# A change to a kernel

A Trainium2 kernel in raw Bass. Each change is traced through the code before it is run; then its result is given, and at the end why.

## The inputs

From the reference program:

~~~python
kernel_name = 'mk_flamingo_gated_d1_seqx_r4_e969a6'
~~~

The reference program's inputs, by name, type and shape:

~~~text
x: float32 [4, 512, 256]
ctx_1024: float32 [4, 512, 256]
g_xattn: float32 [1]
g_ffn: float32 [1]
L0_xattn_igate_w: float32 [8, 768]
L0_xattn_igate_b: float32 [8]
L0_xattn_fgate_w: float32 [8, 768]
L0_xattn_fgate_b: float32 [8]
L0_xattn_ln_scale: float32 [256]
L0_ffn_gate_w: float32 [8, 256]
L0_ffn_lb_bias: float32 [8]
L0_ffn_w1: float32 [8, 256, 256]
L0_ffn_w2: float32 [8, 256, 256]
L0_ffn_cfc: float32 [256, 256]
L0_ffn_cproj: float32 [256, 256]
~~~

## The kernel

This version passes the check below. Parts that the changes do not touch are left out, as marked.

~~~python
from contextlib import ExitStack
import numpy as np
# ... lines 3 to 8 stand in the diff
AX = mybir.AxisListType
P = 128
B, S, D = 4, 512, 256
NH, DH = 8, 32
C = S // P
KC = D // P
NBH = B * NH
HG = NH // 4
DV = DH + 1
GV = 4 * DV
E = 8
NE = E + 1
# ... lines 21 to 31 stand in the diff
            return es.enter_context(nc.sbuf_tensor(name, shape, dt))
        def sem(name):
            return es.enter_context(nc.semaphore(name))
        x_all = sb("x_all", [P, B, C, D])
# ... lines 36 to 42 stand in the diff
        w_stage = sb("w_stage", [P, 3, 2, KC, D])
        xT = qT2[:].rearrange("p t b k s -> p (t b k s)").bitcast(F32).rearrange("p (b k s) -> p b k s", b=B, k=KC)
# ... lines 45 to 50 stand in the diff
        pick3 = sb("pick3", [96, NBH], BF16)
        is_head = sb("is_head", [NBH, 4])
        head_rows = sb("head_rows", [NBH, P])
        is_group = sb("is_group", [NBH, B * HG])
# ... lines 55 to 58 left out
        before = sb("before", [P, E, E])
        consts = sb("consts", [P, D + E + 2])
        tanhs = sb("tanhs", [P, 2])
# ... lines 62 to 67 left out
        route = sb("route", [P, KC, E])
# ... lines 69 to 87 left out
        rs2 = sb("rs2", [P, 2, C])
        nb2 = sb("nb2", [P, 2, C])
        minus1 = sb("minus1", [P, C])
        k_wt = sb("k_wt", [P, C - 1, D])
        d_sb = sb("d_sb", [P, 2, S])
        p_sb = sb("p_sb", [P, PS, S])
# ... lines 94 to 98 left out
        h_n = sb("h_n", [P, C, D])
        zeros_c = h_n[:, 0].bitcast(BF16)
        lo_rows = p_sb[0:NBH, 0:2]
        relu_z = q_tok[:, :, :, :].rearrange("p a c d -> p a (c d)").rearrange("p a (h s) -> p a h s", h=KC)
        values = vaug[:].rearrange("p b c h d -> p (b c h d)")
# ... lines 104 to 117 stand in the diff
        l_ctx = [sem(f"l_ctx{b}") for b in range(B)]
        l_w = [sem(f"l_w{i}") for i in range(3)]
        l_gate, l_bias, l_consts, l_route = sem("l_gate"), sem("l_bias"), sem("l_consts"), sem("l_route")
        stored = sem("stored")
        g_step = sem("g_step")
        ident_ok, const_ok, ones_ok = sem("ident_ok"), sem("const_ok"), sem("ones_ok")
        before_ok = sem("before_ok")
        tanh_ok, gain_ok = sem("tanh_ok"), sem("gain_ok")
        pad_ok = sem("pad_ok")
        v_step = sem("v_step")
# ... lines 128 to 141 left out
        k_wt_ok, d_ok, exp_ok, qk_ok, p_ok, pv_ok = (
            sem(n) for n in ("k_wt_ok", "d_ok", "exp_ok", "qk_ok", "p_ok", "pv_ok"))
        local_ok, masked_ok, carry_ok, state_ok, inter_ok, scaled_ok, comb_ok = (
            sem(n) for n in ("local_ok", "masked_ok", "carry_ok", "state_ok", "inter_ok", "scaled_ok", "comb_ok"))
        n0_ok, n1_ok, n2_ok, n3_ok, hn_ok, stA_ok, mvA_ok, varA_ok, rsA_ok, hl_ok, gained_ok, x1_ok = (
            sem(n) for n in ("n0_ok", "n1_ok", "n2_ok", "n3_ok", "hn_ok", "stA_ok", "mvA_ok", "varA_ok", "rsA_ok", "hl_ok", "gained_ok", "x1_ok"))
# ... lines 148 to 158 stand in the diff
            def load_x(b):
                sp.dma_start(x_all[:, b], x[b].rearrange("(c p) d -> p c d", p=P)).then_inc(l_x[b], 16)
            def load_kT(b):
                sp.dma_start(kT_stage[:, b], ctxT[b].rearrange("(k p) s -> p k s", p=P)).then_inc(l_kT[b], 16)
# ... lines 163 to 196 left out
            with sp.Fori(2, B) as b:
                next_group(b, 0)
                for i in range(3):
                    if i == 2:
# ... lines 201 to 208 stand in the diff
        def _(gp):
            g = nc.gpsimd
            g.memset(ident[:], 0.0).then_inc(g_step, 1)
            gp.wait_ge(g_step, 1)
            g.affine_select(out=ident[:], in_=ident[:], compare_op=ALU.not_equal, fill=1.0, base=0,
                            pattern=[[-1, P]], channel_multiplier=1).then_inc(ident_ok, 1)
# ... lines 215 to 293 left out
            def add_residual(t):
                for half in range(2):
# ... lines 296 to 298 left out
                    g.tensor_tensor(h_n[:, at], h_n[:, at], ln_gain[:].unsqueeze(1).to_broadcast([P, 2, D]),
                                    ALU.mult).then_inc(gained_ok, 1)
                    gp.wait_ge(gained_ok, n)
                    g.tensor_tensor(x_all[:, t, at].rearrange("p c d -> p (c d)"),
                                    x_all[:, t, at].rearrange("p c d -> p (c d)"),
# ... lines 304 to 310 stand in the diff
                e = 3 * (b - 1) + i
                gp.wait_ge(w_hi_ok, e + 1)
                g.tensor_tensor(w_lo[:, e].rearrange("p a k d -> p (a k d)"),
                                w_stage[:, i].rearrange("p a k d -> p (a k d)"),
                                w_hi[:, e].rearrange("p a k d -> p (a k d)"), ALU.subtract).then_inc(w_ok, 1)
            gp.wait_ge(ex_ok, 1)
            gp.wait_ge(l_ctx[0], 16 * C)
            weigh_keys(0)
            g.memset(before[:], 1.0).then_inc(g_step, 1)
# ... lines 320 to 325 stand in the diff
            gp.wait_ge(mid_ok, 1)
            gp.wait_ge(l_ctx[1], 16 * C)
            weigh_keys(1)
            for b in range(1, B):
# ... lines 330 to 334 left out
                if b + 1 < B:
                    gp.wait_ge(l_ctx[b + 1], 16 * C)
# ... lines 337 to 364 stand in the diff
            def transpose_q(b):
                if b >= 2:
                    pe.wait_ge(q_lo_ok, KC * (b - 1))
                pe.wait_ge(q_ok, b + 1)
                for k in range(KC):
                    for c in range(C):
                        last = nc.tensor.transpose(bank[2 + 2 * (b % 2) + k][:, c * P:(c + 1) * P],
# ... lines 372 to 480 left out
            with pe.Fori(1, B) as b:
                batch(b, False)
            def transpose_x(b):
                lo = 2 * (b % 2)
                pe.wait_ge(xn_ok, b + 1)
# ... lines 486 to 565 stand in the diff
            act.wait_ge(l_consts, 16)
            s.activation(tanhs[:], consts[:, D + E:D + E + 2], ACT.Tanh).then_inc(tanh_ok, 1)
            s.preload_act_table_set("natural_log_exp_and_others")
            def normalise(to, data, rs, nb, done, chunks=range(C)):
                for c in chunks:
                    last = s.activation(to[:, c, :], data[:, c, :], ACT.Identity, bias=nb[:, c:c + 1], scale=rs[:, c:c + 1])
                if done is not None:
                    last.then_inc(done, 1)
# ... lines 574 to 625 left out
            def state_high(b, hg):
# ... lines 627 to 630 left out
                s.activation(state2[:, 0, hg], state[:, hg], ACT.Copy).then_inc(state_hi_ok, 1)
            def normaliseA(t, half):
                if half == 0:
                    act.wait_ge(rsA_ok, t + 1)
                normalise(h_n[:], h_n[:], rs2[:, 0], nb2[:, 0], hl_ok, (2 * half, 2 * half + 1))
# ... lines 636 to 642 stand in the diff
                    if j % 4 == 1:
                        state_high(b, j // 4)
                    if before and j in (0, 2, 4):
# ... lines 646 to 651 stand in the diff
            batch(1, 1)
            with act.Fori(2, B) as b:
                batch(b, 2)
            def copy_x(b):
                lo = 2 * (b % 2)
                for k in range(KC):
# ... lines 658 to 701 stand in the diff
            steps = [0]
            def step(ins):
                steps[0] += 1
                ins.then_inc(v_step, 1)
                dve.wait_ge(v_step, steps[0])
# ... lines 707 to 806 left out
            def group_combine(b, hg):
                n = b * HG + hg
                dve.wait_ge(inter_ok, n + 1)
                v.tensor_tensor(carried[:].rearrange("p c (h d) -> p c h d", h=4),
                                bank[6][:, 0:(C - 1) * GV].rearrange("p (c h d) -> p c h d", c=C - 1, h=4),
                                ex[:, 1:C, bass.ds(NBH + n * 4, 4)].unsqueeze(3).to_broadcast([P, C - 1, 4, DV]),
                                ALU.mult).then_inc(scaled_ok, 1)
                dve.wait_ge(pv_ok, (n + 1) * 4)
                h4 = h_sum[:, :, hg * 4:hg * 4 + 4, :].rearrange("p c h d -> p c (h d)")
                v.tensor_copy(h4[:, 0], bank[4][:, 0:GV])
                dve.wait_ge(scaled_ok, n + 1)
                v.tensor_tensor(h4[:, 1], bank[4][:, GV:2 * GV], carried[:, 0], ALU.add)
                v.tensor_tensor(h4[:, 2:4], bank[5][:, 0:2 * GV].rearrange("p (c g) -> p c g", c=2),
                                carried[:, 1:3], ALU.add).then_inc(comb_ok, 1)
# ... lines 821 to 895 left out
            with dve.Fori(2, B) as b:
                batch(b, 2)
            def low_x(b):
                lo = 2 * (b % 2)
                for k in range(KC):
# ... lines 901 to 947 stand in the diff
                    at = slice(2 * half, 2 * half + 2)
                    dve.wait_ge(hl_ok, 2 * t + half + 1)
                    step(v.tensor_tensor(h_n[:, at], h_n[:, at], ln_gain[:].unsqueeze(1).to_broadcast([P, 2, D]), ALU.mult))
# ... lines 951 to 1000 stand in the diff
    from concourse.bass_utils import run_bass_kernel_spmd
# ... lines 1002 to 1004 left out
    up = np.concatenate([halves(a(L0_ffn_cfc)[None]), halves(a(L0_ffn_w1))], 1)
    down = np.concatenate([halves(a(L0_ffn_cproj)[None]), halves(a(L0_ffn_w2))], 1)
    gates = np.concatenate([a(L0_xattn_igate_w), a(L0_xattn_fgate_w)], 0)
    arrays = {
# ... lines 1009 to 1013 left out
        "gate_b": np.stack([np.tile(a(L0_xattn_igate_b), B), np.tile(a(L0_xattn_fgate_b), B)], 1),
        "row": np.concatenate([a(L0_xattn_ln_scale), a(L0_ffn_lb_bias), a(g_xattn), a(g_ffn)])[None],
        "route_w": a(L0_ffn_gate_w).T.reshape(KC, P, E).transpose(1, 0, 2),
    }
    arrays = {n: np.ascontiguousarray(v) for n, v in arrays.items()}
# ... lines 1019 to 1024 stand in the diff
~~~

## The check

Each version is built for the chip and then run in the instruction-level simulator with its race detector on. The run must end, and the outputs must be finite and agree with the reference within bounds. A version can fail by a data race, a semaphore race, a deadlock, NaN or inf, wrong values, a read of memory that it has not written, or a refusal by the build. The simulator fills memory that was never written with NaN and refuses most reads of bytes that still belong to an earlier tile.

## Change 1, to the kernel above

~~~diff
--- before.py
+++ after.py
@@ -3,6 +3,8 @@
 import concourse.bass as bass
 from concourse import mybir
 F32 = mybir.dt.float32
+I32 = mybir.dt.int32
+U32 = mybir.dt.uint32
 BF16 = mybir.dt.bfloat16
 ALU = mybir.AluOpType
 ACT = mybir.ActivationFunctionType
@@ -21,11 +23,20 @@
 PS = 4
 LAG = 2
 MIXED = 3
+T = B * S
+UNIT = 256
+HALF = UNIT // P
+BLOCKS = T // UNIT + 1
+REGION = BLOCKS * UNIT
+NU = (2 * T + E * (UNIT - 1)) // UNIT
+ROW = D + 2
+XB, YB = 4, 3
+NOWHERE = 1 << 20
 LN_EPS, EPS, W_EPS = 1e-5, 1e-6, 1e-6
 SCALE = float(DH) ** -0.5
 NEG = -1e30
 LOWEST = -3.0e38
-def gated_block(nc, x, ctx, ctxT, experts, gate_w, gate_b, row, route_w, out):
+def gated_block(nc, x, ctx, ctxT, experts, gate_w, gate_b, row, route_w, xs, ys, out):
     es = ExitStack()
     with es:
         def sb(name, shape, dt=F32):
@@ -36,7 +47,7 @@
         qT2 = sb("qT2", [P, 2, B, KC, S], BF16)
         kT2 = sb("kT2", [P, 2, B, KC, S], BF16)
         q_pad = sb("q_pad", [P, 2, NH, S], BF16)
-        xn = sb("xn", [P, B, C, D])
+        img01 = sb("img01", [P, 2, C, 2, ROW])
         vaug = sb("vaug", [P, B, C, NH, DV])
         w_hi = sb("w_hi", [P, NE, 2, KC, D], BF16)
         w_lo = sb("w_lo", [P, NE, 2, KC, D], BF16)
@@ -45,6 +56,12 @@
         xT_hi, xT_lo = kT2[:, 0], kT2[:, 1]
         kT_stage = w_hi[:].rearrange("p e a k d -> p (e a k d)").bitcast(F32)[:, 0:B * KC * S]\
             .rearrange("p (b k s) -> p b k s", b=B, k=KC)
+        img2 = q_pad[:].rearrange("p t h s -> p (t h s)").bitcast(F32)[:, 0:C * 2 * ROW]\
+            .rearrange("p (c k d) -> p c k d", c=C, k=2)
+        img3 = w_stage[:].rearrange("p i a k d -> p (i a k d)")[:, 0:C * 2 * ROW]\
+            .rearrange("p (c k d) -> p c k d", c=C, k=2)
+        def img(b):
+            return img01[:, b] if not isinstance(b, int) or b < 2 else (img2, img3)[b - 2]
         ident = sb("ident", [P, P])
         ident_b = sb("ident_b", [P, P], BF16)
         mask = sb("mask", [P, C, P], BF16)
@@ -104,14 +121,49 @@
         sq = values[:, 0:KC * S].rearrange("p (h s) -> p h s", h=KC)
         sq_hi, sq_lo = (values[:, i * KC * S:(i + 1) * KC * S].bitcast(BF16)
                         .rearrange("p (t h s) -> p t h s", t=2, h=KC) for i in (1, 2))
-        logits = sb("logits", [P, B * C, E])
-        biased = sb("biased", [P, B * C, E])
-        lead, tied = (t[:, 0:2].rearrange("p a s -> p (a s)").rearrange("p (t n) -> p t n", t=B * C)
-                          for t in (d_sb, p_sb))
-        rank = sb("rank", [P, B * C, E])
-        probs = sb("probs", [P, B * C, E])
-        total = sb("total", [P, B * C])
-        weight = sb("weight", [P, B * C, NE])
+        unit_z, unit_sq = relu_z[:, :, 0], sq
+        unit_hi, unit_lo = (t[:, :, 0].rearrange("p u (h s) -> p u h s", h=KC) for t in (sq_hi, sq_lo))
+        y_sb = p_sb[:].rearrange("p a s -> p (a s)")[:, 0:YB * HALF * D].rearrange("p (u j d) -> p u j d", u=YB, j=HALF)
+        x_in = img01[:].rearrange("p b c k d -> p (b c k d)")[:, 0:XB * HALF * ROW].rearrange("p (u j d) -> p u j d", u=XB, j=HALF)
+        xu = q_pad[:].rearrange("p t h s -> p (t h s)")[:, 2 * C * 2 * ROW:][:, 0:4 * KC * UNIT]\
+            .rearrange("p (u t k s) -> p u t k s", u=2, t=2, k=KC)
+        y_tok = [t[:].rearrange("p t b k s -> p (t b k s)").bitcast(F32)
+                 .rearrange("p (b c k d) -> p b c k d", b=2, c=C, k=2) for t in (qT2, kT2)]
+        ltri = sb("ltri", [P, P], BF16)
+        ones_b = sb("ones_b", [P, P], BF16)
+        fill = sb("fill", [P, ROW])
+        logits = sb("logits", [P, B, C, E])
+        probs = sb("probs", [P, B, C, E])
+        biased = sb("biased", [P, C, E])
+        lead, tied = (t[:, 0:1].rearrange("p a s -> p (a s)")[:, at:at + C * E * E].rearrange("p (t n) -> p t n", t=C)
+                      for t, at in ((d_sb, 0), (d_sb, C * E * E)))
+        rank = sb("rank", [P, C, E])
+        chosen = sb("chosen", [P, C, E], BF16)
+        onehot = sb("onehot", [P, 2, C, E])
+        picked = sb("picked", [P, 2, C, E])
+        prob_k = sb("prob_k", [P, 2, C])
+        total = sb("total", [P, C])
+        pos = sb("pos", [P, C, E])
+        slot = sb("slot", [P, B, 2, C], I32)
+        base = sb("base", [P, E])
+        first_row = sb("first_row", [P, E])
+        first_row_i = sb("first_row_i", [P, E], I32)
+        multiples = sb("multiples", [P, E])
+        multiples_i = sb("multiples_i", [P, E], I32)
+        unit_no = sb("unit_no", [P, NU])
+        unit_no_i = sb("unit_no_i", [P, NU], I32)
+        count = sb("count", [1, E])
+        over = sb("over", [1, E, E])
+        n_units = sb("n_units", [1, E])
+        zeros8 = sb("zeros8", [1, E])
+        unit_end = sb("unit_end", [1, E])
+        jump = sb("jump", [1, E])
+        passed = d_sb[0:1, 1, 0:NU * E].rearrange("p (u e) -> p u e", u=NU)
+        n_passed = sb("n_passed", [1, NU])
+        block_of = sb("block_of", [1, NU])
+        tail_tab = sb("tail_tab", [1, E], I32)
+        block_tab = sb("block_tab", [1, 24], I32)
+        expert_tab = sb("expert_tab", [1, 24], I32)
         bank = [es.enter_context(nc.psum_tensor(f"bank{i}", [P, 512], F32)) for i in range(8)]
         l_x = [sem(f"l_x{b}") for b in range(B)]
         l_kT = [sem(f"l_kT{b}") for b in range(B)]
@@ -148,11 +200,19 @@
         stB_ok, mvB_ok, varB_ok, rsB_ok, xn_ok = (sem(n) for n in ("stB_ok", "mvB_ok", "varB_ok", "rsB_ok", "xn_ok"))
         w_hi_ok, w_ok = sem("w_hi_ok"), sem("w_ok")
         xT_psum, xT_hi_ok, xT_f_ok, xT_lo_ok = sem("xT_psum"), sem("xT_hi_ok"), sem("xT_f_ok"), sem("xT_lo_ok")
-        biased_ok, lead_ok = sem("biased_ok"), sem("lead_ok")
-        logit_psum, logit_ok, sel_exp_ok = (
-            sem(n) for n in ("logit_psum", "logit_ok", "sel_exp_ok"))
+        logit_psum, logit_ok, sel_exp_ok = (sem(n) for n in ("logit_psum", "logit_ok", "sel_exp_ok"))
+        chosen_ok, pos_psum, pos_free, slot_ok = (sem(n) for n in ("chosen_ok", "pos_psum", "pos_free", "slot_ok"))
+        route_const, fill_ok, row_ok, table_ok = (sem(n) for n in ("route_const", "fill_ok", "row_ok", "table_ok"))
         up_ok, relu_ok, hi_ok, sq_ok, lo_ok, down_ok, acc_ok = (
             sem(n) for n in ("up_ok", "relu_ok", "hi_ok", "sq_ok", "lo_ok", "down_ok", "acc_ok"))
+        sent, filled = sem("sent"), sem("filled")
+        l_unit = [sem(f"l_unit{i}") for i in range(XB)]
+        u_x, u_hi, u_lo, u_up, u_relu, u_sq_hi, u_sq, u_sq_lo, u_down = (
+            sem(n) for n in ("u_x", "u_hi", "u_lo", "u_up", "u_relu", "u_sq_hi", "u_sq", "u_sq_lo", "u_down"))
+        u_ya, u_yb = sem("u_ya"), sem("u_yb")
+        returned = [sem(f"returned{i}") for i in range(YB)]
+        l_y = [sem(f"l_y{b}") for b in range(B)]
+        y_first, y_ok = sem("y_first"), sem("y_ok")
         block = es.enter_context(nc.Block())
         @block.sync
         def _(sp):
@@ -201,8 +261,31 @@
                         next_group(b, 1)
                     sp.wait_ge(w_ok, 3 * (b - 2) + i + 2)
                     load_expert(b, i)
+            sp.wait_ge(fill_ok, 1)
+            sp.dma_start(xs[E * REGION:].rearrange("(j p) d -> p j d", p=P),
+                         fill[:].unsqueeze(1).to_broadcast([P, HALF, ROW])).then_inc(filled, 16)
+            sp.wait_ge(table_ok, 1)
+            tails = [sp.value_load(tail_tab[0:1, e:e + 1], min_val=e * REGION, max_val=e * REGION + T) for e in range(E)]
+            for e in range(E):
+                sp.dma_start(xs[bass.ds(tails[e], UNIT)].rearrange("(j p) d -> p j d", p=P),
+                             fill[:].unsqueeze(1).to_broadcast([P, HALF, ROW])).then_inc(filled, 16)
+            sp.wait_ge(table_ok, 2)
+            sp.wait_ge(filled, 16 * (E + 1))
+            sp.wait_ge(sent, 16 * 2 * C * B)
+            for u in range(NU):
+                at = sp.value_load(block_tab[0:1, u:u + 1], min_val=0, max_val=E * BLOCKS)
+                if u >= XB:
+                    sp.wait_ge(returned[(u - XB) % YB], 16 * HALF * ((u - XB) // YB + 1))
+                sp.dma_start(x_in[:, u % XB], xs[bass.ds(at * UNIT, UNIT)].rearrange("(j p) d -> p j d", p=P))\
+                    .then_inc(l_unit[u % XB], 16)
+            sp.wait_ge(acc_ok, B)
+            for i in range(YB):
+                sp.wait_ge(returned[i], 16 * HALF * len(range(i, NU, YB)))
             for b in range(B):
-                sp.wait_ge(acc_ok, (NE - 1) * B + b + 1)
+                sp.dma_start(y_tok[b // 2][:, b % 2], ys[b * S * 2:(b + 1) * S * 2].rearrange("(c p k) d -> p c k d", p=P, k=2))\
+                    .then_inc(l_y[b], 16)
+            for b in range(B):
+                sp.wait_ge(y_ok, b + 1)
                 sp.dma_start(out[b].rearrange("(c p) d -> p c d", p=P), x_all[:, b]).then_inc(stored, 16)
             sp.wait_ge(stored, 16 * B)
         @block.gpsimd
@@ -304,7 +387,7 @@
                                     h_n[:, at].rearrange("p c d -> p (c d)"), ALU.add).then_inc(x1_ok, 1)
             def expert_norm(t):
                 if t > 0:
-                    gp.wait_ge(xn_ok, t)
+                    gp.wait_ge(row_ok, t)
                 gp.wait_ge(mvB_ok, t + 1)
                 rsqrt(mv2[:, 1], rs2[:, 1], nb2[:, 1], varB_ok, negB_ok, t + 1, rsB_ok)
             def low_part(b, i):
@@ -320,6 +403,22 @@
             gp.wait_ge(g_step, 14)
             g.affine_select(out=before[:], in_=before[:], compare_op=ALU.is_gt, fill=0.0, base=0,
                             pattern=[[1, E], [-1, E]], channel_multiplier=0).then_inc(before_ok, 1)
+            g.memset(ones_b[:], 1.0).then_inc(g_step, 1)
+            g.memset(fill[:, 0:D], 0.0)
+            g.memset(fill[:, D + 1:], 0.0)
+            g.memset(fill[:, D:D + 1].bitcast(I32), NOWHERE).then_inc(fill_ok, 1)
+            gp.wait_ge(g_step, 15)
+            g.affine_select(out=ltri[:], in_=ones_b[:], compare_op=ALU.is_gt, fill=0.0, base=0,
+                            pattern=[[1, P]], channel_multiplier=-1).then_inc(route_const, 1)
+            g.iota(first_row_i[:], [[REGION, E]], base=0, channel_multiplier=0)
+            g.iota(multiples_i[:], [[UNIT, E]], base=0, channel_multiplier=0)
+            g.iota(unit_no_i[:], [[1, NU]], base=0, channel_multiplier=0).then_inc(g_step, 1)
+            gp.wait_ge(g_step, 16)
+            g.tensor_copy(first_row[:], first_row_i[:])
+            g.tensor_copy(base[:], first_row_i[:])
+            g.tensor_copy(multiples[:], multiples_i[:])
+            g.tensor_copy(unit_no[:], unit_no_i[:])
+            g.memset(zeros8[:], 0.0).then_inc(route_const, 1)
             g.memset(total[:], 0.0).then_inc(w_ok, 1)
             gp.wait_ge(gain_ok, 1)
             gp.wait_ge(am3_ok, 1)
@@ -337,28 +436,37 @@
                     weigh_keys(b + 1)
                 add_residual(b - 1)
                 low_part(b, 2)
-            def low_x(b):
-                gp.wait_ge(xT_f_ok, KC * (b + 1))
-                g.tensor_tensor(xT_lo[:, b].rearrange("p k s -> p (k s)"), xT[:, b].rearrange("p k s -> p (k s)"),
-                                xT_hi[:, b].rearrange("p k s -> p (k s)"), ALU.subtract).then_inc(xT_lo_ok, KC)
-            gp.wait_ge(xT_lo_ok, KC)
-            low_x(1)
+            def name_rows(b):
+                words = img(b)[:, :, :, D].bitcast(I32)
+                if b == 2:
+                    gp.wait_ge(qk_ok, B * NH)
+                g.iota(words, [[2 * P, C], [1, 2]], base=2 * b * S, channel_multiplier=2).then_inc(g_step, 1)
+            def send(b, k, c):
+                g.indirect_dma_start(
+                    out=xs, out_offset=bass.IndirectOffsetOnAxis(ap=slot[:, b, k, c:c + 1].bitcast(U32), axis=0),
+                    in_=img(b)[:, c, k, :], in_offset=None, bounds_check=E * REGION - 1, oob_is_err=False).then_inc(sent, 16)
             expert_norm(B - 2)
+            for b in range(B):
+                name_rows(b)
+            gp.wait_ge(g_step, 16 + B)
             attention_norm(B - 1)
-            low_x(2)
-            expert_norm(B - 1)
-            def compare(n, at):
-                count = len(range(C * B)[at])
-                gp.wait_ge(logit_ok, n + 1)
-                g.tensor_tensor(biased[:, at], logits[:, at],
-                                consts[:, D:D + E].unsqueeze(1).to_broadcast([P, count, E]), ALU.add).then_inc(biased_ok, 1)
-                gp.wait_ge(biased_ok, n + 1)
-                g.tensor_tensor(lead[:, at].rearrange("p t (j i) -> p t j i", j=E),
-                                biased[:, at].unsqueeze(2).to_broadcast([P, count, E, E]),
-                                biased[:, at].unsqueeze(3).to_broadcast([P, count, E, E]), ALU.subtract).then_inc(lead_ok, 1)
-            compare(0, slice(0, 3 * C))
-            low_x(B - 1)
-            compare(1, slice(3 * C, B * C))
+            for b in range(B):
+                gp.wait_ge(slot_ok, b + 1)
+                gp.wait_ge(row_ok, b + 1)
+                for k in range(2):
+                    for c in range(C):
+                        send(b, k, c)
+                    if b == 0 and k == 0:
+                        expert_norm(B - 1)
+            for u in range(NU):
+                gp.wait_ge(l_unit[u % XB], 16 * (u // XB + 1))
+                gp.wait_ge(u_ya, u + 1)
+                gp.wait_ge(u_yb, u + 1)
+                for j in range(HALF):
+                    g.indirect_dma_start(
+                        out=ys, out_offset=bass.IndirectOffsetOnAxis(ap=x_in[:, u % XB, j, D:D + 1].bitcast(U32), axis=0),
+                        in_=y_sb[:, u % YB, j, :], in_offset=None, bounds_check=2 * T - 1, oob_is_err=False)\
+                        .then_inc(returned[u % YB], 16)
         @block.tensor
         def _(pe):
             mm = nc.tensor.matmul
@@ -486,80 +594,140 @@
                 for k in range(KC):
                     for c in range(C):
                         last = nc.tensor.transpose(bank[lo + k][:, c * P:(c + 1) * P],
-                                                   xn[:, b, c, k * P:(k + 1) * P], ident[:])
+                                                   img(b)[:, c, 0, k * P:(k + 1) * P], ident[:])
                     last.then_inc(xT_psum, 1)
-            def router(b, to, at):
+            def router(b):
                 pe.wait_ge(xT_f_ok, KC * (b + 1))
+                if b >= 2:
+                    pe.wait_ge(pos_free, b - 1)
                 for c in range(C):
                     for k in range(KC):
-                        last = mm(to[:, at + c * E:at + (c + 1) * E], xT[:, b, k, c * P:(c + 1) * P], route[:, k, :],
+                        last = mm(bank[7 - b % 2][:, c * E:(c + 1) * E], xT[:, b, k, c * P:(c + 1) * P], route[:, k, :],
                                   start=(k == 0), stop=(k == KC - 1))
                 last.then_inc(logit_psum, 1)
-            def up(e, b):
-                n = e * B + b
+            def places(b):
+                to = bank[7 - b % 2]
+                pe.wait_ge(chosen_ok, b + 1)
+                pe.wait_ge(logit_ok, b + 1)
+                flat = chosen[:].rearrange("p c e -> p (c e)")
+                mm(to[:, 64:64 + C * E], ltri[:], flat, start=True, stop=False)
+                for c in range(C - 1):
+                    n = C - 1 - c
+                    mm(to[:, 64 + (c + 1) * E:64 + C * E].rearrange("p (c e) -> p c e", c=n), ones_b[:],
+                       chosen[:, c:c + 1, :].to_broadcast([P, n, E]), start=False, stop=(c == C - 2))
+                for c in range(C):
+                    last = mm(to[:, 128:128 + E], ones_b[:], chosen[:, c, :], start=(c == 0), stop=(c == C - 1))
+                last.then_inc(pos_psum, 1)
+            def up(b):
                 if b == 0:
-                    pe.wait_ge(w_ok, e + 2)
-                if not isinstance(n, int) or n >= 2:
-                    pe.wait_ge(relu_ok, KC * (n - 1))
+                    pe.wait_ge(w_ok, 2)
+                if b >= 2:
+                    pe.wait_ge(relu_ok, KC * (b - 1))
                 for h in range(KC):
                     for k in range(KC):
                         for m, (w, xx) in enumerate(((w_hi, xT_hi), (w_hi, xT_lo), (w_lo, xT_hi))):
-                            last = mm(bank[2 * (b % 2) + h][:], w[:, e, 0, k, h * P:(h + 1) * P], xx[:, b, k, :],
+                            last = mm(bank[2 * (b % 2) + h][:], w[:, 0, 0, k, h * P:(h + 1) * P], xx[:, b, k, :],
                                       start=(k == 0 and m == 0), stop=(k == KC - 1 and m == MIXED - 1))
                     last.then_inc(up_ok, 1)
-            def down(e, b):
-                n = e * B + b
-                pe.wait_ge(hi_ok, KC * (n + 1))
-                pe.wait_ge(lo_ok, KC * (n + 1))
-                if not isinstance(n, int) or n >= 2:
-                    pe.wait_ge(acc_ok, n - 1)
+            def down(b):
+                pe.wait_ge(hi_ok, KC * (b + 1))
+                pe.wait_ge(lo_ok, KC * (b + 1))
+                if b >= 1:
+                    pe.wait_ge(acc_ok, b)
                 for c in range(C):
                     for h in range(KC):
                         for m, (s, w) in enumerate(((sq_hi, w_hi), (sq_hi, w_lo), (sq_lo, w_hi))):
                             at = (c % 2) * D
-                            last = mm(bank[4 + 2 * (b % 2) + c // 2][:, at:at + D],
-                                      s[:, b % 2, h, c * P:(c + 1) * P], w[:, e, 1, h, :],
+                            last = mm(bank[4 + c // 2][:, at:at + D],
+                                      s[:, b % 2, h, c * P:(c + 1) * P], w[:, 0, 1, h, :],
                                       start=(h == 0 and m == 0), stop=(h == KC - 1 and m == MIXED - 1))
                 last.then_inc(down_ok, 1)
             def split_x(b):
                 pe.wait_ge(xT_hi_ok, KC * (b + 1))
                 pe.wait_ge(xT_lo_ok, KC * (b + 1))
+            def unit_transpose(u):
+                pe.wait_ge(l_unit[u % XB], 16 * (u // XB + 1))
+                if u >= 2:
+                    pe.wait_ge(u_lo, u - 1)
+                    pe.wait_ge(u_hi, u - 1)
+                for k in range(KC):
+                    for j in range(HALF):
+                        last = nc.tensor.transpose(bank[u % 2][:, (k * HALF + j) * P:(k * HALF + j + 1) * P],
+                                                   x_in[:, u % XB, j, k * P:(k + 1) * P], ident[:])
+                last.then_inc(u_x, 1)
+            def unit_up(u, e):
+                pe.wait_ge(u_hi, u + 1)
+                pe.wait_ge(u_lo, u + 1)
+                if u >= 2:
+                    pe.wait_ge(u_relu, u - 1)
+                for h in range(KC):
+                    for k in range(KC):
+                        for m, (w, part) in enumerate(((w_hi, 0), (w_hi, 1), (w_lo, 0))):
+                            last = mm(bank[2 + u % 2][:, h * UNIT:(h + 1) * UNIT], w[:, e, 0, k, h * P:(h + 1) * P],
+                                      xu[:, u % 2, part, k, :],
+                                      start=(k == 0 and m == 0), stop=(k == KC - 1 and m == MIXED - 1))
+                last.then_inc(u_up, 1)
+            def unit_down(u, e):
+                pe.wait_ge(u_sq_hi, u + 1)
+                pe.wait_ge(u_sq_lo, u + 1)
+                if u >= 2:
+                    pe.wait_ge(u_ya, u - 1)
+                    pe.wait_ge(u_yb, u - 1)
+                for j in range(HALF):
+                    for h in range(KC):
+                        for m, (s, w) in enumerate(((unit_hi, w_hi), (unit_hi, w_lo), (unit_lo, w_hi))):
+                            last = mm(bank[4 + u % 2][:, j * D:(j + 1) * D],
+                                      s[:, u % 2, h, j * P:(j + 1) * P], w[:, e, 1, h, :],
+                                      start=(h == 0 and m == 0), stop=(h == KC - 1 and m == MIXED - 1))
+                last.then_inc(u_down, 1)
             pe.wait_ge(exp_ok, B * NH)
             transpose_x(0)
             head_values(B - 1, NH - 2)
             head_values(B - 1, NH - 1)
             pe.wait_ge(p_ok, B * NH)
             transpose_x(1)
+            pe.wait_ge(l_route, 16)
+            pe.wait_ge(route_const, 2)
+            pe.wait_ge(comb_ok, HG * B)
+            router(0)
             split_x(0)
-            up(0, 0)
+            up(0)
+            router(1)
+            places(0)
             split_x(1)
-            up(0, 1)
-            pe.wait_ge(comb_ok, HG * B)
+            up(1)
             pe.wait_ge(relu_ok, KC)
             transpose_x(2)
-            down(0, 0)
-            down(0, 1)
-            pe.wait_ge(l_route, 16)
+            places(1)
+            down(0)
+            router(2)
+            down(1)
+            places(2)
+            pe.wait_ge(relu_ok, 2 * KC)
+            transpose_x(3)
             split_x(2)
-            up(0, 2)
-            pe.wait_ge(acc_ok, 1)
-            for b in range(3):
-                router(b, bank[4], b * C * E)
-            transpose_x(3)
-            pe.wait_ge(logit_ok, 1)
-            down(0, 2)
-            pe.wait_ge(acc_ok, 2)
-            router(3, bank[6], 0)
+            up(2)
+            router(3)
             split_x(3)
-            up(0, 3)
-            pe.wait_ge(logit_ok, 2)
-            with pe.Fori(1, NE) as e:
-                up(e, 0)
-                down(e - 1, B - 1)
-                for b in range(1, B):
-                    up(e, b)
-                    down(e, b - 1)
-            down(NE - 1, B - 1)
+            up(3)
+            places(3)
+            down(2)
+            down(3)
+            pe.wait_ge(w_ok, NE + 1)
+            pe.wait_ge(relu_ok, B * KC)
+            pe.wait_ge(acc_ok, B)
+            pe.wait_ge(table_ok, 2)
+            of = [pe.value_load(expert_tab[0:1, u:u + 1], min_val=1, max_val=E) for u in range(2)]
+            unit_transpose(0)
+            unit_transpose(1)
+            unit_up(0, of[0])
+            for u in range(NU):
+                if u + 2 < NU:
+                    of.append(pe.value_load(expert_tab[0:1, u + 2:u + 3], min_val=1, max_val=E))
+                    unit_transpose(u + 2)
+                if u + 1 < NU:
+                    unit_up(u + 1, of[u + 1])
+                unit_down(u, of[u])
         @block.scalar
         def _(act):
             s = nc.scalar
@@ -636,7 +804,9 @@
             def normaliseB(t, half):
                 if half == 0:
                     act.wait_ge(rsB_ok, t + 1)
-                normalise(xn[:, t], x_all[:, t], rs2[:, 1], nb2[:, 1], xn_ok if half else None, (2 * half, 2 * half + 1))
+                normalise(img(t)[:, :, 0, 0:D], x_all[:, t], rs2[:, 1], nb2[:, 1], xn_ok if half else None, (2 * half, 2 * half + 1))
+            def second_rows(t, half):
+                normalise(img(t)[:, :, 1, 0:D], x_all[:, t], rs2[:, 1], nb2[:, 1], row_ok if half else None, (2 * half, 2 * half + 1))
             def batch(b, before):
                 for j in range(NH):
                     head_exp(b, j)
@@ -646,6 +816,7 @@
                         high_part(b, j // 2)
                     if before > 1 and j in (3, 7):
                         normaliseB(b - 2, j // 4)
+                        second_rows(b - 2, j // 4)
                     if before and j in (5, 6):
                         normaliseA(b - 1, j - 5)
             batch(0, 0)
@@ -658,44 +829,76 @@
                     act.wait_ge(xT_psum, KC * b + k + 1)
                     s.activation(xT_hi[:, b, k, :], bank[lo + k][:], ACT.Copy).then_inc(xT_hi_ok, 1)
                     s.activation(xT[:, b, k, :], bank[lo + k][:], ACT.Copy).then_inc(xT_f_ok, 1)
-            def relu(e, b):
-                n = e * B + b
+            def relu(b):
                 for h in range(KC):
-                    act.wait_ge(up_ok, KC * n + h + 1)
-                    if not isinstance(n, int) or n >= 2:
-                        act.wait_ge(sq_ok, KC * (n - 2) + h + 1)
+                    act.wait_ge(up_ok, KC * b + h + 1)
+                    if b >= 2:
+                        act.wait_ge(sq_ok, KC * (b - 2) + h + 1)
                     s.activation(relu_z[:, b % 2, h, :], bank[2 * (b % 2) + h][:], ACT.Relu).then_inc(relu_ok, 1)
                 for h in range(KC):
-                    act.wait_ge(relu_ok, KC * n + h + 1)
-                    if not isinstance(n, int) or n >= 2:
-                        act.wait_ge(down_ok, n - 1)
+                    act.wait_ge(relu_ok, KC * b + h + 1)
+                    if b >= 2:
+                        act.wait_ge(down_ok, b - 1)
                     s.activation(sq_hi[:, b % 2, h, :], relu_z[:, b % 2, h, :], ACT.Square).then_inc(hi_ok, 1)
+            def copy_logits(b):
+                act.wait_ge(logit_psum, b + 1)
+                s.activation(logits[:, b].rearrange("p c e -> p (c e)"), bank[7 - b % 2][:, 0:C * E],
+                             ACT.Copy).then_inc(logit_ok, 1)
+                act.wait_ge(logit_ok, b + 1)
+                s.activation(probs[:, b], logits[:, b], ACT.Exp, scale=-1.0).then_inc(sel_exp_ok, 1)
             copy_x(0)
             copy_x(1)
-            relu(0, 0)
+            copy_logits(0)
+            relu(0)
+            copy_logits(1)
+            act.wait_ge(qk_ok, B * NH)
             normaliseB(B - 2, 0)
             normaliseB(B - 2, 1)
-            relu(0, 1)
-            copy_x(2)
             normaliseA(B - 1, 0)
             normaliseA(B - 1, 1)
-            def copy_logits(n, bank_of, chunks):
-                count = len(range(C * B)[chunks])
-                act.wait_ge(logit_psum, 3 if n == 1 else 4)
-                s.activation(logits[:, chunks].rearrange("p t e -> p (t e)"), bank_of[:, 0:count * E],
-                             ACT.Copy).then_inc(logit_ok, 1)
-                act.wait_ge(logit_ok, n)
-                s.activation(probs[:, chunks], logits[:, chunks], ACT.Exp, scale=-1.0).then_inc(sel_exp_ok, 1)
-            relu(0, 2)
+            relu(1)
+            second_rows(B - 2, 0)
+            second_rows(B - 2, 1)
+            copy_x(2)
+            copy_logits(2)
+            act.wait_ge(w_ok, NE + 1)
             normaliseB(B - 1, 0)
             normaliseB(B - 1, 1)
-            copy_logits(1, bank[4], slice(0, 3 * C))
+            second_rows(B - 1, 0)
+            second_rows(B - 1, 1)
             copy_x(3)
-            copy_logits(2, bank[6], slice(3 * C, B * C))
-            relu(0, 3)
-            with act.Fori(1, NE) as e:
-                for b in range(B):
-                    relu(e, b)
+            relu(2)
+            copy_logits(3)
+            relu(3)
+            def unit_high(u):
+                act.wait_ge(u_x, u + 1)
+                if u >= 2:
+                    act.wait_ge(u_up, u - 1)
+                s.activation(xu[:, u % 2, 0].rearrange("p k s -> p (k s)"), bank[u % 2][:], ACT.Copy).then_inc(u_hi, 1)
+            def unit_relu(u):
+                act.wait_ge(u_up, u + 1)
+                if u >= 2:
+                    act.wait_ge(u_sq, u - 1)
+                s.activation(unit_z[:, u % 2], bank[2 + u % 2][:], ACT.Relu).then_inc(u_relu, 1)
+                act.wait_ge(u_relu, u + 1)
+                if u >= 2:
+                    act.wait_ge(u_down, u - 1)
+                s.activation(unit_hi[:, u % 2].rearrange("p h s -> p (h s)"), unit_z[:, u % 2], ACT.Square).then_inc(u_sq_hi, 1)
+            def unit_y(u):
+                act.wait_ge(u_down, u + 1)
+                if u >= YB:
+                    act.wait_ge(returned[u % YB], 16 * HALF * (u // YB))
+                s.activation(y_sb[:, u % YB, 0], bank[4 + u % 2][:, 0:D], ACT.Copy,
+                             scale=x_in[:, u % XB, 0, D + 1:D + 2]).then_inc(u_ya, 1)
+            act.wait_ge(lo_ok, B * KC)
+            act.wait_ge(down_ok, B)
+            unit_high(0)
+            unit_high(1)
+            for u in range(NU):
+                unit_relu(u)
+                if u + 2 < NU:
+                    unit_high(u + 2)
+                unit_y(u)
         @block.vector
         def _(dve):
             v = nc.vector
@@ -901,47 +1104,115 @@
                     dve.wait_ge(xT_f_ok, KC * b + k + 1)
                     v.tensor_tensor(xT_lo[:, b, k, :], bank[lo + k][:], xT_hi[:, b, k, :],
                                     ALU.subtract).then_inc(xT_lo_ok, 1)
-            def square(e, b):
-                n = e * B + b
+            def square(b):
                 for h in range(KC):
-                    dve.wait_ge(relu_ok, KC * n + h + 1)
-                    if not isinstance(n, int) or n >= 1:
-                        dve.wait_ge(lo_ok, KC * (n - 1) + h + 1)
+                    dve.wait_ge(relu_ok, KC * b + h + 1)
+                    if b >= 1:
+                        dve.wait_ge(lo_ok, KC * (b - 1) + h + 1)
                     v.tensor_tensor(sq[:, h, :], relu_z[:, b % 2, h, :], relu_z[:, b % 2, h, :],
                                     ALU.mult).then_inc(sq_ok, 1)
                 for h in range(KC):
-                    dve.wait_ge(sq_ok, KC * n + h + 1)
-                    dve.wait_ge(hi_ok, KC * n + h + 1)
+                    dve.wait_ge(sq_ok, KC * b + h + 1)
+                    dve.wait_ge(hi_ok, KC * b + h + 1)
+                    if b >= 2:
+                        dve.wait_ge(down_ok, b - 1)
                     v.tensor_tensor(sq_lo[:, b % 2, h, :], sq[:, h, :], sq_hi[:, b % 2, h, :],
                                     ALU.subtract).then_inc(lo_ok, 1)
-            def accumulate(e, b):
-                n = e * B + b
-                dve.wait_ge(down_ok, n + 1)
-                if not isinstance(n, int) or n >= B:
-                    dve.wait_ge(acc_ok, n - B + 1)
+            def accumulate(b):
+                dve.wait_ge(down_ok, b + 1)
                 for c in range(C):
                     at = (c % 2) * D
-                    last = v.scalar_tensor_tensor(x_all[:, b, c, :], bank[4 + 2 * (b % 2) + c // 2][:, at:at + D],
-                                                  weight[:, b * C + c, bass.ds(e, 1)], x_all[:, b, c, :],
-                                                  ALU.mult, ALU.add)
+                    last = v.scalar_tensor_tensor(x_all[:, b, c, :], bank[4 + c // 2][:, at:at + D],
+                                                  tanhs[:, 1:2], x_all[:, b, c, :], ALU.mult, ALU.add)
                 last.then_inc(acc_ok, 1)
-            def weigh_experts(n, at):
-                count = len(range(C * B)[at])
-                dve.wait_ge(lead_ok, n)
-                step(v.scalar_tensor_tensor(tied[:, at], lead[:, at], 0.0, before[:].rearrange("p j i -> p (j i)")
-                                            .unsqueeze(1).to_broadcast([P, count, E * E]), ALU.is_equal, ALU.mult))
-                step(v.scalar_tensor_tensor(lead[:, at], lead[:, at], 0.0, tied[:, at], ALU.is_gt, ALU.add))
-                step(v.tensor_reduce(rank[:, at], lead[:, at].rearrange("p t (j i) -> p t j i", j=E), AX.X, ALU.add))
-                dve.wait_ge(sel_exp_ok, n)
-                step(v.tensor_scalar(probs[:, at], probs[:, at], 1.0, None, ALU.add))
-                step(v.reciprocal(probs[:, at], probs[:, at]))
-                step(v.scalar_tensor_tensor(probs[:, at], rank[:, at], 1.5, probs[:, at], ALU.is_lt, ALU.mult))
-                step(v.tensor_reduce(total[:, at], probs[:, at], AX.X, ALU.add))
-                step(v.tensor_scalar(total[:, at], total[:, at], W_EPS, None, ALU.add))
-                step(v.reciprocal(total[:, at], total[:, at]))
-                step(v.tensor_scalar(total[:, at], total[:, at], tanhs[:, 1:2], None, ALU.mult))
-                step(v.tensor_tensor(weight[:, at, 1:NE], probs[:, at], total[:, at].unsqueeze(2).to_broadcast([P, count, E]),
-                                     ALU.mult))
+            def choose(b):
+                dve.wait_ge(logit_ok, b + 1)
+                step(v.tensor_tensor(biased[:], logits[:, b], consts[:, D:D + E].unsqueeze(1).to_broadcast([P, C, E]), ALU.add))
+                step(v.tensor_tensor(lead[:].rearrange("p t (j i) -> p t j i", j=E),
+                                     biased[:].unsqueeze(2).to_broadcast([P, C, E, E]),
+                                     biased[:].unsqueeze(3).to_broadcast([P, C, E, E]), ALU.subtract))
+                step(v.scalar_tensor_tensor(tied[:], lead[:], 0.0, before[:].rearrange("p j i -> p (j i)")
+                                            .unsqueeze(1).to_broadcast([P, C, E * E]), ALU.is_equal, ALU.mult))
+                step(v.scalar_tensor_tensor(lead[:], lead[:], 0.0, tied[:], ALU.is_gt, ALU.add))
+                step(v.tensor_reduce(rank[:], lead[:].rearrange("p t (j i) -> p t j i", j=E), AX.X, ALU.add))
+                if b >= 1:
+                    dve.wait_ge(pos_psum, b)
+                v.tensor_scalar(chosen[:], rank[:], 1.5, None, ALU.is_lt).then_inc(chosen_ok, 1)
+                v.tensor_scalar(onehot[:, 0], rank[:], 0.0, None, ALU.is_equal)
+                step(v.tensor_scalar(onehot[:, 1], rank[:], 1.0, None, ALU.is_equal))
+            def weigh(b):
+                dve.wait_ge(sel_exp_ok, b + 1)
+                step(v.tensor_scalar(probs[:, b], probs[:, b], 1.0, None, ALU.add))
+                step(v.reciprocal(probs[:, b], probs[:, b]))
+                step(v.tensor_tensor(picked[:], onehot[:], probs[:, b].unsqueeze(1).to_broadcast([P, 2, C, E]), ALU.mult))
+                step(v.tensor_reduce(prob_k[:], picked[:], AX.X, ALU.add))
+                step(v.scalar_tensor_tensor(total[:], prob_k[:, 0], W_EPS, prob_k[:, 1], ALU.add, ALU.add))
+                step(v.reciprocal(total[:], total[:]))
+                step(v.tensor_scalar(total[:], total[:], tanhs[:, 1:2], None, ALU.mult))
+                if b == 2:
+                    dve.wait_ge(qk_ok, B * NH)
+                if b == 3:
+                    dve.wait_ge(w_ok, NE + 1)
+                step(v.tensor_tensor(img(b)[:, :, :, D + 1].rearrange("p c k -> p k c"), prob_k[:],
+                                     total[:].unsqueeze(1).to_broadcast([P, 2, C]), ALU.mult))
+            def place(b):
+                at = bank[7 - b % 2]
+                dve.wait_ge(pos_psum, b + 1)
+                step(v.tensor_tensor(pos[:], at[:, 64:64 + C * E].rearrange("p (c e) -> p c e", c=C),
+                                     base[:].unsqueeze(1).to_broadcast([P, C, E]), ALU.add))
+                v.tensor_tensor(base[:], at[:, 128:128 + E], base[:], ALU.add).then_inc(pos_free, 1)
+                step(v.tensor_tensor(picked[:], onehot[:], pos[:].unsqueeze(1).to_broadcast([P, 2, C, E]), ALU.mult))
+                v.tensor_reduce(pos[:, 0:2, 0:C], picked[:], AX.X, ALU.add).then_inc(v_step, 1)
+                steps[0] += 1
+                dve.wait_ge(v_step, steps[0])
+                v.tensor_copy(slot[:, b], pos[:, 0:2, 0:C]).then_inc(slot_ok, 1)
+            def tables():
+                dve.wait_ge(pos_free, B)
+                v.tensor_copy(tail_tab[:], base[0:1]).then_inc(table_ok, 1)
+                step(v.tensor_tensor(count[:], base[0:1], first_row[0:1], ALU.subtract))
+                step(v.tensor_tensor(over[:], count[:].unsqueeze(2).to_broadcast([1, E, E]),
+                                     multiples[0:1].unsqueeze(1).to_broadcast([1, E, E]), ALU.is_gt))
+                step(v.tensor_reduce(n_units[:], over[:], AX.X, ALU.add))
+                v.tensor_scalar(jump[:], n_units[:], -1.0, float(BLOCKS), ALU.mult, ALU.add)
+                step(v.tensor_tensor_scan(unit_end[:], n_units[:], zeros8[:], 0.0, ALU.add, ALU.add))
+                step(v.tensor_tensor(passed[:], unit_end[:].unsqueeze(1).to_broadcast([1, NU, E]),
+                                     unit_no[0:1].unsqueeze(2).to_broadcast([1, NU, E]), ALU.is_le))
+                step(v.tensor_reduce(n_passed[:], passed[:], AX.X, ALU.add))
+                v.tensor_scalar(expert_tab[:, 0:NU], n_passed[:], float(E - 1), 1.0, ALU.min, ALU.add)
+                step(v.tensor_tensor(passed[:], passed[:], jump[:].unsqueeze(1).to_broadcast([1, NU, E]), ALU.mult))
+                step(v.tensor_reduce(block_of[:], passed[:], AX.X, ALU.add))
+                step(v.tensor_tensor(block_of[:], block_of[:], unit_no[0:1], ALU.add))
+                v.tensor_scalar(block_tab[:, 0:NU], block_of[:], float(E * BLOCKS), None, ALU.min).then_inc(table_ok, 1)
+            def unit_low(u):
+                dve.wait_ge(u_hi, u + 1)
+                if u >= 2:
+                    dve.wait_ge(u_up, u - 1)
+                v.tensor_tensor(xu[:, u % 2, 1].rearrange("p k s -> p (k s)"), bank[u % 2][:],
+                                xu[:, u % 2, 0].rearrange("p k s -> p (k s)"), ALU.subtract).then_inc(u_lo, 1)
+            def unit_square(u):
+                dve.wait_ge(u_relu, u + 1)
+                if u >= 2:
+                    dve.wait_ge(u_sq_lo, u - 1)
+                v.tensor_tensor(unit_sq[:, u % 2], unit_z[:, u % 2], unit_z[:, u % 2], ALU.mult).then_inc(u_sq, 1)
+                dve.wait_ge(u_sq, u + 1)
+                dve.wait_ge(u_sq_hi, u + 1)
+                if u >= 2:
+                    dve.wait_ge(u_down, u - 1)
+                v.tensor_tensor(unit_lo[:, u % 2].rearrange("p h s -> p (h s)"), unit_sq[:, u % 2],
+                                unit_hi[:, u % 2].rearrange("p h s -> p (h s)"), ALU.subtract).then_inc(u_sq_lo, 1)
+            def unit_y(u):
+                dve.wait_ge(u_down, u + 1)
+                if u >= YB:
+                    dve.wait_ge(returned[u % YB], 16 * HALF * (u // YB))
+                v.tensor_scalar(y_sb[:, u % YB, 1], bank[4 + u % 2][:, D:2 * D], x_in[:, u % XB, 1, D + 1:D + 2], None,
+                                ALU.mult).then_inc(u_yb, 1)
+            def combine(b):
+                y = y_tok[b // 2][:, b % 2]
+                dve.wait_ge(l_y[b], 16)
+                for k in range(2):
+                    v.tensor_tensor(x_all[:, b], x_all[:, b], y[:, :, k, :], ALU.add).then_inc((y_first, y_ok)[k], 1)
+                    if k == 0:
+                        dve.wait_ge(y_first, b + 1)
             def last_residual():
                 t = B - 1
                 for half in range(2):
@@ -951,50 +1222,60 @@
                     v.tensor_tensor(x_all[:, t, at].rearrange("p c d -> p (c d)"),
                                     x_all[:, t, at].rearrange("p c d -> p (c d)"),
                                     h_n[:, at].rearrange("p c d -> p (c d)"), ALU.add).then_inc(x1_ok, 1)
-            low_x(0)
-            group_combine(B - 1, 1)
+            dve.wait_ge(route_const, 2)
+            dve.wait_ge(before_ok, 1)
             statsB(B - 2, 0)
             statsB(B - 2, 1)
             dve.wait_ge(stB_ok, 2 * (B - 1))
             meanB()
+            low_x(0)
+            group_combine(B - 1, 1)
             norm_max(B - 1)
             norm_eps(B - 1)
             norm_divide(B - 1)
             statsA(B - 1)
             dve.wait_ge(stA_ok, B)
             meanA()
-            step(v.tensor_copy(weight[:, :, 0], tanhs[:, 1:2].to_broadcast([P, B * C])))
-            square(0, 0)
-            square(0, 1)
-            accumulate(0, 0)
+            choose(0)
+            weigh(0)
+            place(0)
+            low_x(1)
             last_residual()
             dve.wait_ge(rsB_ok, B - 1)
             statsB(B - 1, 0)
             statsB(B - 1, 1)
             dve.wait_ge(stB_ok, 2 * B)
             meanB()
-            accumulate(0, 1)
-            square(0, 2)
-            dve.wait_ge(before_ok, 1)
-            weigh_experts(1, slice(0, 3 * C))
-            square(0, 3)
-            accumulate(0, 2)
-            square(1, 0)
-            accumulate(0, 3)
-            square(1, 1)
-            accumulate(1, 0)
-            weigh_experts(2, slice(3 * C, B * C))
-            square(1, 2)
-            accumulate(1, 1)
-            square(1, 3)
-            accumulate(1, 2)
-            with dve.Fori(2, NE) as e:
-                square(e, 0)
-                accumulate(e - 1, B - 1)
-                for b in range(1, B):
-                    square(e, b)
-                    accumulate(e, b - 1)
-            accumulate(NE - 1, B - 1)
+            choose(1)
+            weigh(1)
+            place(1)
+            square(0)
+            square(1)
+            accumulate(0)
+            low_x(2)
+            choose(2)
+            weigh(2)
+            place(2)
+            accumulate(1)
+            low_x(3)
+            square(2)
+            choose(3)
+            weigh(3)
+            place(3)
+            tables()
+            square(3)
+            accumulate(2)
+            accumulate(3)
+            dve.wait_ge(down_ok, B)
+            unit_low(0)
+            unit_low(1)
+            for u in range(NU):
+                unit_square(u)
+                if u + 2 < NU:
+                    unit_low(u + 2)
+                unit_y(u)
+            for b in range(B):
+                combine(b)
 def kernel(x, ctx_1024, g_xattn, g_ffn, L0_xattn_igate_w, L0_xattn_igate_b, L0_xattn_fgate_w, L0_xattn_fgate_b,
            L0_xattn_ln_scale, L0_ffn_gate_w, L0_ffn_lb_bias, L0_ffn_w1, L0_ffn_w2, L0_ffn_cfc, L0_ffn_cproj):
     import concourse.bacc as bacc
@@ -1019,6 +1300,8 @@
     nc = bacc.Bacc("TRN2", target_bir_lowering=False, num_devices=1)
     args = {n: nc.dram_tensor(n, v.shape, F32, kind="ExternalInput").ap() for n, v in arrays.items()}
     out = nc.dram_tensor("out", (B, S, D), F32, kind="ExternalOutput").ap()
-    gated_block(nc, out=out, **args)
+    xs = nc.dram_tensor("xs", (E * REGION + UNIT, ROW), F32).ap()
+    ys = nc.dram_tensor("ys", (2 * T, D), F32).ap()
+    gated_block(nc, xs=xs, ys=ys, out=out, **args)
     r = run_bass_kernel_spmd(nc, [arrays], core_ids=[0])
     return r.results[0]["out"]
~~~

### Trace

1. The hunks in order.
- Constants: T=2048, UNIT=256, HALF=2, BLOCKS=9, REGION=2304, NU=(4096+2040)//256=23, ROW=258; DRAM scratch `xs`, `ys`.
- `xn` becomes `img01`; `img2` aliases `q_pad`, `img3` aliases `w_stage`.
- New aliases `unit_z`, `unit_hi`, `unit_lo`, `y_sb` (on `p_sb`), `x_in` (on `img01`), `xu` (on `q_pad`), `y_tok` (on `qT2`, `kT2`); small routing tables.
- New semaphores `sent`, `filled`, `l_unit`, `u_*`, `returned`, `l_y`, `y_ok`.
- Sync: fills, unit loads, y loads, stores.
- GpSimd: `row_ok` wait, constants, `name_rows`, scatters; `low_x` and `compare` removed.
- TensorE: `router` and `places` on banks 7/6, `down` on banks 4/5, unit loop on banks 0 to 5.
- ScalarE: `second_rows`, `copy_logits`, `unit_high`, `unit_relu`, `unit_y`.
- VectorE: `choose`, `weigh`, `place`, `tables`, unit functions, `combine`.

2. SBUF. Removed per partition: `xn` 16384, `biased` 512, `rank` 512, `weight` 576, `total` 64. Added: `img01` 16512, `fill` 1032, `ltri` and `ones_b` 512, and about 2.3 KiB of tables. Net growth is about 2.4 KiB. The total cannot be formed, since allocations in lines 55 to 98 are left out.

3. Alias bounds. `x_in` takes 4·2·258=2064 floats of the 4128 in `img01`. `img2` takes 2064 floats, that is 4128 bf16, and `xu` starts at 2·4·2·258=4128 and runs 2048 more, inside the 8192 of `q_pad`. `y_sb` takes 1536 of 2048 floats. `lead` and `tied` fill `d_sb[:, 0]` with 256 each; `passed` takes 184 of row 1. All fit.

4. `g_step`. The printed wait at 14 precedes the `before` select. The `ones_b` memset gives 15, the last iota 16, the four `name_rows` give 20 = `16 + B`. The counts agree. `route_const` reaches 2 on one engine and is only waited at 2.

5. Do `copy_x` and `low_x` meet on one bank? `low_x` waits `xT_f_ok >= KC*b+k+1`, raised by the second ScalarE copy of that bank. For b=1 (banks 2, 3) `up(1)` overwrites only after `split_x(1)` waits `xT_lo_ok >= 4`. For b=2, `transpose_x(2)` into banks 0, 1 follows `relu_ok >= 2`; `up(2)` follows `split_x(2)`. For b=3, `relu_ok >= 4` precedes `transpose_x(3)`. Each pair is ordered.

6. Banks 7 and 6. `router(0)` follows `comb_ok >= 8`, so the last `group_combine` has left bank 6. `places(b)` waits `logit_ok >= b+1`, so the ScalarE copy has finished. `router(2)` waits `pos_free >= 1`, raised by the last read of bank 7 in `place(0)`. In `places`, the first matmul has `start=True` on columns 64 to 95, two groups follow one after the other, and the second start on columns 128 to 135 clears bits only after the first group stops. Values survive. The earlier attention use of bank 7 lies in lines left out.

7. `down(1)` reuses banks 4, 5 after `acc_ok >= 1`; `accumulate(0)` waits `down_ok >= 1` and stands before `low_x(2)` on VectorE. `down(1)` follows `router(2)`, which needs only ScalarE's `copy_x(2)` and `pos_free >= 1`. No cycle arises there.

8. Unit loop by hand. Loads u=0 to 3 go freely after `sent >= 512`. Load u=4 waits `returned[0] >= 32`, the scatter of unit 0, which waits `u_ya >= 1` and `u_yb >= 1`. TensorE at trip u=2 issues `unit_transpose(4)` after `unit_down(1)`, so `u_down >= 1` is already issued. ScalarE's `unit_y(0)` follows `unit_high(2)`, which needs `u_x >= 3`, given at trip 0. Trip u=12: load 12 waits `returned[2] >= 32·3`, units 2, 5, 8. Last: `returned[0]` 8 units gives 256, `returned[2]` 7 units gives 224, matching `len(range(i, 23, 3))`. No deadlock shows.

9. Bank `u % 2` in the unit loop. `unit_high(u)` on ScalarE reads it and raises `u_hi`; `unit_low(u)` waits `dve.wait_ge(u_hi, u + 1)` before reading. Serialised. Bank `2 + u % 2` is read by ScalarE alone, and `unit_up` waits `u_relu >= u-1`.

10. Bank `4 + u % 2`. Who reads it after `unit_down(u)`? ScalarE: `act.wait_ge(u_down, u + 1)`, then `s.activation(y_sb[:, u % YB, 0], bank[4 + u % 2][:, 0:D], ...)`. VectorE: `dve.wait_ge(u_down, u + 1)`, then `v.tensor_scalar(y_sb[:, u % YB, 1], bank[4 + u % 2][:, D:2 * D], ...)`. For u=0 both read bank 4, columns 0 to 255 and 256 to 511, all 128 partitions. Does a line order them? VectorE never waits `u_ya`, ScalarE never waits `u_yb`. Before its `unit_y(0)` VectorE runs `unit_low(2)`, waiting `u_hi >= 3`; that comes from `unit_high(2)`, which stands before ScalarE's `unit_y(0)`, not after. ScalarE's earlier waits at trip 0 are `u_up`, `u_relu`, `u_x`, none from VectorE's `unit_y`. Both reads are released by the same increment of `u_down`. The Trainium skill, page "PSUM — Partial Sum Buffer", states that any two engines on one bank and quadrant collide, read against read included, also on disjoint columns. This is an unordered pair on every one of the 23 units.

11. Earlier SBUF pairs. In `place`, `v.tensor_tensor(base[:], at[:, 128:128 + E], base[:], ...)` reads `base` written in the previous `place`; `step` waits on later VectorE instructions lie between. `tables` waits `pos_free >= 4` before reading `base`. `slot[:, b]` is copied from `pos` without a following step, and the next write of `pos` comes after the steps of `choose`. `img(2)` word D is written after `qk_ok >= 32`. `name_rows(3)` writes `w_stage` memory; the last `low_part` read is on GpSimd itself, with the waits of `expert_norm(B - 2)` between; whether these cover it rests on lines left out, so a race here is possible and would also be a data race.

12. DRAM. The tail fills write `xs[tail : tail+256]` while scatters may be in flight. Scatter rows lie below each expert's final `base`, fills start at it, and tail ≤ e·2304+2048 keeps them in the region. Loads wait `filled >= 144` and `sent >= 512`. Fill rows carry `NOWHERE`, above `bounds_check=2*T-1`, and are dropped. Every token has ranks 0 and 1, so all 4096 rows of `ys` are written before the `l_y` loads, which follow the `returned` waits.

13. Operands. New VectorE instructions take at most one PSUM input, GpSimd touches no PSUM, and the indirect DMAs are issued from GpSimd as required. On register use for eight tails and 23 unrolled `value_load` calls per engine the Trainium skill does not say; a build refusal remains a small chance.

14. Weighing. The reads of bank `4 + u % 2` by ScalarE and VectorE in the two `unit_y` functions are unordered on every schedule and start from one increment; this ranks first among the faults shown. The `w_stage` reuse is only possible and falls in the same class. A refusal over space or registers would come earlier but follows from no printed line. The forecast is a PSUM bank conflict at unit 0, bank 4.

Verdict before the run: it fails with a data race (chance of passing: 14 in 100).

### Result

The version failed with a data race.

~~~text
PsumBankConflict: PSUM bank conflict (core 0): Activation READ(bank4) and the earlier DVE READ(bank4) both use PSUM bank 4, partitions 0-31, and nothing orders them: the earlier instruction is DVE instruction #393 and engine Activation is only synchronized with DVE instructions through #391.
Prior Instruction I-6215 : DVE TensorScalarPtr wait:S[u_down]>=1 out=[dt.float32@p_sb_set+256:[[2048, 128], [1, 256]]] in=[dt.float32@bank4_set+256:[[512, 128], [1, 256]], dt.float32@img01_set+515:[[4128, 128], [1, 1]]] op0=AluOpType.mult reverse0=False op1=AluOpType.bypass reverse1=False apply_transpose=False is_tensor_scalar_addr=False is_scalar_tensor_tensor=False is_tensor_tensor_scan=False negate_second_output=False  update:S[u_yb]++1
Current Instruction I-5136 : ACT Activation wait:S[u_down]>=1 out=[dt.float32@p_sb_set:[[2048, 128], [1, 256]]] in=[dt.float32@bank4_set:[[512, 128], [1, 256]], 0, dt.float32@img01_set+257:[[4128, 128], [1, 1]], 0] func=ActivationFunctionType.Copy  update:S[u_ya]++1
~~~

## Trying a fix

Step 10 found this: `u_down>=1` releases both reads of bank 4, I-5136 (ScalarE, `u_ya`) and I-6215 (VectorE, `u_yb`), while ScalarE is synchronized only through DVE #391, not #393. VectorE must wait for `u_ya`; ScalarE's half also starts earlier in `unit_y`'s consumers.

~~~diff
--- before.py
+++ after.py
@@ -1205,4 +1205,5 @@
                 if u >= YB:
                     dve.wait_ge(returned[u % YB], 16 * HALF * (u // YB))
+                dve.wait_ge(u_ya, u + 1)
                 v.tensor_scalar(y_sb[:, u % YB, 1], bank[4 + u % 2][:, D:2 * D], x_in[:, u % XB, 1, D + 1:D + 2], None,
                                 ALU.mult).then_inc(u_yb, 1)
~~~

Each VectorE read now follows ScalarE's read of the same unit, and `unit_down(u + 2)` already waits for both before refilling the bank. ScalarE's `unit_y(u)` needs only `unit_low(u)`, earlier squares and scatters of earlier units from the others, so the new wait closes no cycle. The later unit trips, scatters and `combine` were not reached before; their counts agree by hand, and a hidden fault there is the remaining risk. Chance of passing: 85 in 100.

The patched version passed the check.

The run confirms that `dve.wait_ge(u_ya, u + 1)` cures the fault; the patched version was not run on a chip. It gives up the overlap of one unit's two reads; ScalarE waiting for `u_yb` would serve too. "ScalarE's half also starts earlier" is false: `u_down` releases both. "Needs only `unit_low(u)`, earlier squares" is false: `unit_down(u)` waits `u_sq_lo >= u + 1`, raised by `unit_square(u)`, and `unit_up(u + 1)`, which stands before it on TensorE where there is a next unit, waits `u_lo >= u + 2`, raised by `unit_low(u + 1)`. Both stand before VectorE's `unit_y(u)`, so the new wait still closes no cycle.

## Why change 1 failed

The rule comes from the Trainium skill, page "PSUM — Partial Sum Buffer": two engines may not use one bank and 32-partition quadrant at once, reads and disjoint columns included. On a chip, overlapping reads raise `PSUM_COLLISION` and mostly return wrong data. Before the change, VectorE's `accumulate` alone read all columns of each result of `down`, so each of these results had one reader.

The trace in hindsight. Step 10 decided it, naming both reads and the first unit. Step 8 holds: the wait of load u=4 is 16·HALF·1 = 32, and the order on TensorE at trip u=2 and the last counts (256, 224) recompute correctly. One figure in step 2 is slightly high: 20360 bytes added less 18048 removed is 2312 bytes per partition, about 2.3 KiB, not 2.4 KiB; nothing rests on it. Steps 2, 6 and 11 rested on left-out lines. The patched version keeps the allocations, the `value_load` calls and `name_rows(3)` unchanged, so space and registers suffice for the build, and the `w_stage` doubt of step 11 drew no report in the simulator.

To carry over. When a change splits the evacuation of a matmul result between ScalarE and VectorE, check the PSUM bank and quadrant each one reads: reads of different columns of one bank and quadrant can collide unless something orders them, and a semaphore that releases both does not.
